# A change to a kernel

A Trainium2 kernel in raw Bass. Each change is traced through the code before it is run; then its result is given, and at the end why.

## The inputs

From the reference program:

~~~python
kernel_name = 'mk_macaron_d1_jaxref_r8_e4ce5d'
~~~

The reference program's inputs, by name, type and shape:

~~~text
L0_attn_x: float32 [2, 512, 256]
L0_attn_ln1_g: float32 [256]
L0_attn_ln1_b: float32 [256]
L0_attn_ln2_g: float32 [256]
L0_attn_ln2_b: float32 [256]
L0_attn_tm_decay: float32 [256]
L0_attn_tm_first: float32 [256]
L0_attn_tm_mk: float32 [1, 1, 256]
L0_attn_tm_mv: float32 [1, 1, 256]
L0_attn_tm_mr: float32 [1, 1, 256]
L0_attn_Wk: float32 [256, 256]
L0_attn_Wv: float32 [256, 256]
L0_attn_Wr: float32 [256, 256]
L0_attn_Wo: float32 [256, 256]
L0_attn_cm_mk: float32 [1, 1, 256]
L0_attn_cm_mr: float32 [1, 1, 256]
L0_attn_Wkey: float32 [1024, 256]
L0_attn_Wval: float32 [256, 1024]
L0_attn_Wcr: float32 [256, 256]
L0_ffn_router_w: float32 [8, 256]
L0_ffn_shared_gate: float32 [176, 256]
L0_ffn_shared_up: float32 [176, 256]
L0_ffn_shared_down: float32 [256, 176]
L0_ffn_w_gate: float32 [8, 176, 256]
L0_ffn_w_up: float32 [8, 176, 256]
L0_ffn_w_down: float32 [8, 256, 176]
~~~

## The kernel

This version passes the check below. Parts that the changes do not touch are left out, as marked.

~~~python
from contextlib import ExitStack
import concourse.bass as bass
import numpy as np
from concourse import mybir
B, S, H = 2, 512, 256
E, I, TOPK = 8, 176, 2
FF = 4 * H
P = 128
T = S // P
KH = H // P
EC = E * I // P
SC = 2
SR = I // SC
CC = EC + SC
MC = FF // P
GW = 104
ROUTER_AT = 96
LN_OF_PASS = [0, 1, 6, 7]
LN_OF_MIX = [2, 4]
LN_OF_CHAN = [3, 5]
BLOCK_OF_LN = [0, 1, 0, 0, 1, 1, 0, 1]
EPS = 1e-5
NO_HISTORY = -1e38
TINY = 1.1754944e-38
G1, B1, G2, B2, FIRST, MIX_R, MIX_K, MIX_V, CMIX_K, CMIX_R = range(10)
NVEC = 10
def expert_rows(c):
    first = c * P // I
    rows = min((first + 1) * I - c * P, P)
    return first, rows, (first + 1 if rows < P else None)
def ring_steps():
    def experts(j, lo, hi):
        return [("expert", j, c) for c in range(lo, hi)]
    def shared(j, s):
        return [("shared", j, s)]
    def mix(w, b):
        return [(w, b, 0)]
    def key(b, lo, hi):
        return [("key", b, i) for i in range(lo, hi)]
    return (experts(0, 0, 2) + shared(0, 0) + experts(0, 2, 5) + shared(0, 1) + experts(0, 5, 7) + shared(1, 0)
            + experts(0, 7, EC)
            + experts(1, 0, 9) + mix("r", 0) + experts(1, 9, 10) + mix("k", 0) + experts(1, 10, EC) + mix("v", 0)
            + shared(1, 1)
            + key(0, 0, 2) + mix("r", 1) + mix("k", 1) + mix("v", 1) + key(0, 2, 4)
            + key(1, 0, 3) + shared(2, 0) + key(1, 3, 4)
            + experts(2, 0, 4) + shared(2, 1) + experts(2, 4, 7) + shared(3, 0) + experts(2, 7, EC)
            + experts(3, 0, 6) + shared(3, 1) + experts(3, 6, EC))
RING = ring_steps()
STEP = {step: n for n, step in enumerate(RING)}
ACT_READS = {"shared": 1, "expert": 1, "r": 2, "k": 0, "v": 0, "key": 2}
DVE_READS = {"shared": 1, "expert": 1, "r": 0, "k": 2, "v": 2, "key": 0}
def act_reads(n):
    return sum(ACT_READS[kind] + (kind == "shared" and i == 0) for kind, _, i in RING[:n + 1])
def dve_reads(n):
    return sum(DVE_READS[kind] for kind, _, _ in RING[:n + 1])
def macaron_kernel(nc, x_d, expert_gu_d, expert_down_d, shared_gu_d, shared_down_d,
                   rkv_d, wo_d, cr_d, key_d, val_d, vec_d, ident_d, tie_d, out_d):
    f32, f32r, bf16 = mybir.dt.float32, mybir.dt.float32r, mybir.dt.bfloat16
    ALU, ACT, AX = mybir.AluOpType, mybir.ActivationFunctionType, mybir.AxisListType
    ctx = ExitStack()
    with ctx:
        def sb(name, shape, dt=f32):
            return ctx.enter_context(nc.sbuf_tensor(name, shape, dt))
        def sem(name):
            return ctx.enter_context(nc.semaphore(name))
# ... lines 66 to 82 left out
        X = sb("X", [P, B, T, H])
        X1 = sb("X1", [P, B, T, H])
        X2 = sb("X2", [P, B, T, H])
# ... lines 86 to 94 left out
        delta = sb("delta", [P, KH, S])
# ... lines 96 to 98 left out
        logitsT = sb("logitsT", [P, S])
        row_max = sb("row_max", [P, B, T])
        shifted = sb("shifted", [P, B, T, E])
        weight = sb("weight", [P, B, T, E])
        row_sum = sb("row_sum", [P, B, T])
        row_inv = sb("row_inv", [P, B, T])
        pair = sb("pair", [P, T, E, E])
# ... lines 106 to 110 left out
        inner = sb("inner", [P, EC, S], bf16)
# ... lines 112 to 116 left out
        sig_cr = sb("sig_cr", [P, T, H])
        silu = sb("silu", [P, MC, S])
        key_stage = mixed[:, 0:2, :, :].rearrange("p a k s -> p (a k s)")
        shared_gu = sig_r[:].rearrange("p k s -> p (k s)")[:, 0:SC * 2 * KH * GW]
        comb_all = silu[:].rearrange("p m s -> p (m s)").bitcast(bf16)[:, 0:EC * S].rearrange("p (c s) -> p c s", s=S)
        sig_f = cr_in[0:SR]
        rwkv = ww_rel
        bank = [ctx.enter_context(nc.psum_tensor(f"bank{n}", [P, S], f32)) for n in range(8)]
        OUT, TR = 4, 6
        def ring_bank(n, side):
            return bank[2 * side + n % 2]
        def tok(n, t):
            return bank[n + t // 2][:, (t % 2) * H:(t % 2 + 1) * H]
        def pair_of(buf, q):
            return buf[:, 2 * q:2 * q + 2, :].rearrange("p t h -> p (t h)")
        x_loaded = [sem(f"x_loaded{b}") for b in range(B)]
# ... lines 133 to 135 left out
        GROUPS = [(0, 2), (2, 5), (5, 8), (8, 11)]
# ... lines 137 to 154 left out
        soft_step = sem("soft_step")
        comb_ready = sem("comb_ready")
        dve_read_ring = sem("dve_read_ring")
# ... lines 158 to 160 left out
        delta_ready = sem("delta_ready")
        mixed_ready = sem("mixed_ready")
        key_in_ready = sem("key_in_ready")
        cr_in_ready = sem("cr_in_ready")
# ... lines 165 to 167 left out
        y_ready = sem("y_ready")
        chan_done = sem("chan_done")
# ... lines 170 to 172 left out
        hT_copied = sem("hT_copied")
        exp_ready = sem("exp_ready")
        combT_ready = sem("combT_ready")
        act_read_ring = sem("act_read_ring")
        e2_ready = sem("e2_ready")
        key_in_hi_ready = sem("key_in_hi_ready")
        sig_cr_ready = sem("sig_cr_ready")
        half_ready = sem("half_ready")
        rstd_ready = sem("rstd_ready")
# ... lines 182 to 186 left out
        x12_ready = sem("x12_ready")
# ... lines 188 to 194 left out
        val_step = sem("val_step")
        val_made = sem("val_made")
# ... lines 197 to 219 left out
        def _(pool):
            g = nc.gpsimd
            def inv_std(q):
                n = 2 if q in LN_OF_MIX else 1
                pool.wait_ge(var_ready, q + 1)
                g.tensor_tensor(rstd[:, q, 0:n, :], var_eps[:, q, 0:n, :], minus_half[:, 0:n, :],
                                ALU.pow).then_inc(rstd_ready, 1)
            firsts = [0]
            def broadcast_comb(j, lo=0, hi=EC):
                pool.wait_ge(combT_ready, j + 1)
                pool.wait_ge(rstd_ready, (2, 2, 8 if lo else 7, 8)[j])
                if j == 1:
                    pool.wait_ge(key_w_lo_ready, 4)
                if j == 2:
                    pool.wait_ge(x12_ready, B)
                for c in range(lo, hi):
                    if j > 0:
                        pool.wait_ge(inner_ready, (j - 1) * EC + c + 1)
                    low, rows, high = expert_rows(c)
                    def row(e):
                        return combT[32 * (e % 4):32 * (e % 4) + 1, e // 4, :]
                    if high is not None:
                        g.partition_broadcast(comb_all[:, c, :], row(high)).then_inc(bcast_first, 1)
                        firsts[0] += 1
                        pool.wait_ge(bcast_first, firsts[0])
                        g.partition_broadcast(comb_all[0:rows, c, :], row(low),
                                              channels=rows).then_inc(bcast_ready, 1)
                    else:
                        g.partition_broadcast(comb_all[:, c, :], row(low)).then_inc(bcast_ready, 1)
                    pool.wait_ge(bcast_ready, j * EC + c + 1)
# ... lines 250 to 260 left out
            def r_over_b(b):
                for k in range(KH):
                    pool.wait_ge(e2_ready, 4 * b + 2 * k + 2)
                    g.tensor_tensor(e2_inv[:, k, :], e2_inv[:, k, :], sig_r[:, k, :], ALU.mult).then_inc(gain_ready, 1)
            def add_x1(b):
                pool.wait_ge(normed_ready, T * (LN_OF_CHAN[b] + 1))
                g.tensor_tensor(X2[:, b], X1[:, b], X2[:, b], ALU.add).then_inc(x12_ready, 1)
            g.memset(minus_half[:, :, :], -0.5).then_inc(half_ready, 1)
            for n, (lo, hi) in enumerate(GROUPS):
                g.dma_start(expert_gu[:, lo:hi].rearrange("p c g k m -> p (c g k m)"),
                            expert_gu_d[:, lo:hi].rearrange("p c g k m -> p (c g k m)")).then_inc(gu_loaded[n], 16)
                if n == 0:
                    pool.wait_ge(half_ready, 1)
                    inv_std(0)
            g.dma_start(expert_down[:, :, :], expert_down_d).then_inc(down_loaded, 16)
            inv_std(1)
            broadcast_comb(0)
            split_key_weights()
            broadcast_comb(1)
            inv_std(2)
            r_over_b(0)
            inv_std(3)
            inv_std(4)
            add_x1(0)
            r_over_b(1)
            inv_std(5)
            inv_std(6)
            add_x1(1)
            broadcast_comb(2, 0, 2)
            inv_std(7)
            broadcast_comb(2, 2, EC)
            broadcast_comb(3)
        @block.scalar
        def _(act):
            a = nc.scalar.activation
            def filled(n, side):
                act.wait_ge(ring_filled, 2 * n + side + 1)
            def copy_actT(j):
                for k in range(KH):
                    act.wait_ge(transposed, KH * LN_OF_PASS[j] + k + 1)
                    a(actT_bf[:, j % 2, k, :], bank[TR + k][:, :], ACT.Copy).then_inc(actT_bf_ready, 1)
                for k in range(KH):
                    a(actT_hi[:, j % 2, k, :], bank[TR + k][:, :], ACT.Copy).then_inc(actT_copied, 1)
            def copy_hT(i, gain, offset):
                for k in range(KH):
                    act.wait_ge(transposed, KH * (i + 2) + k + 1)
                    if i in (1, 3):
                        act.wait_ge(mixed_ready, 3 * (i + 1))
                    if i == 2:
                        act.wait_ge(cr_in_ready, KH)
                    a(hT[:, k, 1:S + 1], bank[TR + k][:, :], ACT.Identity, bias=vec[:, offset, k:k + 1],
                      scale=vec[:, gain, k:k + 1]).then_inc(hT_copied, 1)
            def exp_logits(j):
                act.wait_ge(shift_ready, j + 1)
                a(weight[:, j % 2], shifted[:, j % 2], ACT.Exp).then_inc(exp_ready, 1)
            def copy_combT(j):
                act.wait_ge(combT_made, j + 1)
                if j:
                    act.wait_ge(bcast_ready, j * EC)
                a(combT[:].rearrange("p h s -> p (h s)"), bank[TR + 1][:, :].bitcast(bf16),
                  ACT.Copy).then_inc(combT_ready, 1)
            def expert(j, c):
                n = STEP["expert", j, c]
                filled(n, 0)
                a(sig_bf[:, n % 2, :], ring_bank(n, 0)[:, :], ACT.Sigmoid).then_inc(act_read_ring, 1)
            def shared(j, s):
                n = STEP["shared", j, s]
                filled(n, 0)
                if s == 0:
                    a(logitsT[ROUTER_AT:ROUTER_AT + E, :], ring_bank(n, 0)[ROUTER_AT:ROUTER_AT + E, :],
                      ACT.Copy).then_inc(act_read_ring, 1)
                a(sig_f[:, n % 2, :], ring_bank(n, 0)[0:SR, :], ACT.Sigmoid).then_inc(act_read_ring, 1)
            def r_sigmoid(b):
                n = STEP["r", b, 0]
                if b:
                    act.wait_ge(gain_ready, KH * b)
                for k in range(KH):
                    filled(n, k)
                    a(sig_r[:, k, :], ring_bank(n, k)[:, :], ACT.Sigmoid).then_inc(act_read_ring, 1)
# ... lines 340 to 345 left out
            def cr_sigmoid(b):
                for q in range(2):
                    act.wait_ge(cr_made, 2 * b + q + 1)
                    if b:
                        act.wait_ge(chan_done, 2 * b)
                    a(pair_of(sig_cr, q), bank[TR + q][:, :], ACT.Sigmoid).then_inc(sig_cr_ready, 1)
            def round_key_in(b):
                for k in range(KH):
                    act.wait_ge(key_in_ready, KH * b + k + 1)
                    a(actT_hi[:, b, k, :], key_in[:, k, :], ACT.Copy).then_inc(key_in_hi_ready, 1)
            def key(b, i):
                n = STEP["key", b, i]
                for side in range(2):
                    m = 2 * i + side
                    filled(n, side)
                    if b and m < MC - 1:
                        act.wait_ge(val_step, m + 1)
                    elif b:
                        act.wait_ge(val_made, 2)
                    a(silu[:, m, :], ring_bank(n, side)[:, :], ACT.Silu).then_inc(act_read_ring, 1)
            act.wait_ge(shared_loaded, 16)
            a(shared_gu_hi[:].rearrange("p s g k m -> p (s g k m)"), shared_gu, ACT.Copy).then_inc(shared_hi_ready, 1)
            def experts(j, lo, hi):
                for c in range(lo, hi):
                    expert(j, c)
# ... lines 371 to 376 left out
            copy_combT(0)
            experts(0, 5, 7)
            copy_actT(1)
            shared(1, 0)
            expert(0, 7)
            exp_logits(1)
            experts(0, 8, EC)
            copy_combT(1)
# ... lines 385 to 390 left out
            shared(1, 1)
            copy_hT(1, G2, B2)
            round_key_in(0)
            key(0, 0)
            cr_sigmoid(0)
            key(0, 1)
            copy_hT(2, G1, B1)
            r_sigmoid(1)
            k_exp(1)
            key(0, 2)
            key(0, 3)
            copy_hT(3, G2, B2)
            round_key_in(1)
            key(1, 0)
            cr_sigmoid(1)
            key(1, 1)
            key(1, 2)
            copy_actT(2)
            shared(2, 0)
            key(1, 3)
            exp_logits(2)
            copy_combT(2)
            experts(2, 0, 4)
            shared(2, 1)
            experts(2, 4, 6)
            copy_actT(3)
            expert(2, 6)
            shared(3, 0)
            expert(2, 7)
            exp_logits(3)
            experts(2, 8, EC)
            copy_combT(3)
# ... lines 423 to 426 left out
        def _(dve):
            v = nc.vector
            def filled(n, side):
                dve.wait_ge(ring_filled, 2 * n + side + 1)
            def take_stats(q, src, tiles=range(T)):
                b = BLOCK_OF_LN[q]
                for t in tiles:
                    v.bn_stats(stats[:, q, t, :], src[:, b, t, :]).then_inc(bn_done, 1)
                for t in tiles:
                    dve.wait_ge(bn_done, T * q + t + 1)
                    v.bn_aggr(mv[:, q, t, :], stats[:, q, t, :]).then_inc(aggr_done, 1)
            def finish_stats(q):
                dve.wait_ge(aggr_done, T * (q + 1))
                var = mv[:, q, :, 1]
                last = v.tensor_scalar(var_eps[:, q, 0, :], var, EPS, None, ALU.add)
                if q in LN_OF_MIX:
                    last = v.tensor_scalar(var_eps[:, q, 1, :], var, 1.0 + EPS, EPS * EPS, ALU.mult, ALU.add)
                last.then_inc(var_ready, 1)
            def norm(q, src):
                b = BLOCK_OF_LN[q]
                outer = 1 if q in LN_OF_MIX else 0
                dve.wait_ge(rstd_ready, q + 1)
                for t in range(T):
                    v.tensor_scalar(normed[:, b, t, :], src[:, b, t, :], mv[:, q, t, 0:1], rstd[:, q, outer, t:t + 1],
                                    ALU.subtract, ALU.mult).then_inc(normed_ready, 1)
            def keep_inner_norm(q):
                b = BLOCK_OF_LN[q]
                for t in range(T):
                    v.tensor_scalar(X2[:, b, t, :], X1[:, b, t, :], mv[:, q, t, 0:1], rstd[:, q, 0, t:t + 1],
                                    ALU.subtract, ALU.mult).then_inc(n2_ready, 1)
            def split_actT(j):
                for k in range(KH):
                    dve.wait_ge(actT_copied, KH * j + k + 1)
                    v.tensor_tensor(actT_lo[:, j % 2, k, :], bank[TR + k][:, :],
                                    actT_hi[:, j % 2, k, :].bitcast(f32), ALU.subtract).then_inc(actT_lo_ready, 1)
            def shift_logits(j):
                b = j % 2
                dve.wait_ge(logits_made, j + 1)
                logits = bank[TR][:, 0:T * E].rearrange("p (t e) -> p t e", e=E)
                v.tensor_reduce(row_max[:, b, :], logits, AX.X, ALU.max).then_inc(max_ready, 1)
                dve.wait_ge(max_ready, j + 1)
                v.tensor_tensor(shifted[:, b], logits, row_max[:, b, :].unsqueeze(2).broadcast_to([P, T, E]),
                                ALU.subtract).then_inc(shift_ready, 1)
            def combine_weights(j, parts=range(7)):
                b = j % 2
                w = weight[:, b]
                for part in parts:
                    if part == 0:
                        dve.wait_ge(exp_ready, j + 1)
                        v.tensor_reduce(row_sum[:, b, :], w, AX.X, ALU.add).then_inc(soft_step, 1)
                        continue
                    dve.wait_ge(soft_step, 6 * j + part)
                    if part == 1:
                        v.reciprocal(row_inv[:, b, :], row_sum[:, b, :]).then_inc(soft_step, 1)
                    if part == 2:
                        v.tensor_tensor(w, w, row_inv[:, b, :].unsqueeze(2).broadcast_to([P, T, E]),
                                        ALU.mult).then_inc(soft_step, 1)
                    if part == 3:
                        v.tensor_tensor(pair[:, :, :, :], w.unsqueeze(2).broadcast_to([P, T, E, E]),
                                        w.unsqueeze(3).broadcast_to([P, T, E, E]), ALU.subtract).then_inc(soft_step, 1)
                    if part == 4:
                        v.tensor_tensor(beats[:, :, :, :], pair[:, :, :, :],
                                        tie[:, :, :].unsqueeze(1).broadcast_to([P, T, E, E]),
                                        ALU.is_ge).then_inc(soft_step, 1)
                    if part == 5:
                        v.tensor_reduce(rank[:, :, :], beats[:, :, :, :], AX.X, ALU.add).then_inc(soft_step, 1)
                    if part == 6:
                        if j:
                            dve.wait_ge(combT_made, j)
                        v.scalar_tensor_tensor(comb[:, :, :, 0], rank[:, :, :], float(TOPK), w,
                                               ALU.is_lt, ALU.mult).then_inc(comb_ready, 1)
            def expert(j, c):
                n = STEP["expert", j, c]
                dve.wait_ge(act_read_ring, act_reads(n))
                filled(n, 1)
                v.tensor_tensor(inner[:, c, :], sig_bf[:, n % 2, :], ring_bank(n, 1)[:, :],
                                ALU.mult).then_inc(dve_read_ring, 1)
            def shared(j, s):
                n = STEP["shared", j, s]
                dve.wait_ge(act_read_ring, act_reads(n))
                filled(n, 1)
                v.tensor_tensor(shared_inner[:, j % 2, s, :], sig_f[:, n % 2, :], ring_bank(n, 1)[0:SR, :],
                                ALU.mult).then_inc(dve_read_ring, 1)
            def times_comb(j, lo, hi=None):
                for c in range(lo, lo + 1 if hi is None else hi):
                    dve.wait_ge(bcast_ready, j * EC + c + 1)
                    dve.wait_ge(dve_read_ring, dve_reads(STEP["expert", j, c]))
                    v.tensor_tensor(inner[:, c, :], inner[:, c, :], comb_all[:, c, :], ALU.mult).then_inc(inner_ready, 1)
            def finish_ffn(j, q):
                b = j % 2
                dve.wait_ge(down_made, 2 * j + q + 1)
                v.tensor_tensor(pair_of(normed[:, b], q), bank[OUT + q][:, :], pair_of(normed[:, b], q),
                                ALU.add).then_inc(ffn_sum, 1)
                dve.wait_ge(ffn_sum, 2 * j + q + 1)
                v.scalar_tensor_tensor(pair_of(X1[:, b], q), pair_of(normed[:, b], q), 0.5,
                                       pair_of(X[:, b], q), ALU.mult, ALU.add).then_inc(ffn_done, 1)
                dve.wait_ge(ffn_done, 2 * j + q + 1)
                if j < 2:
                    take_stats(LN_OF_MIX[j], X1, (2 * q, 2 * q + 1))
            deltas = [0]
            def take_delta():
                for k in range(KH):
                    deltas[0] += 1
                    dve.wait_ge(hT_copied, deltas[0])
                    v.tensor_tensor(delta[:, k, :], hT[:, k, 1:S + 1], hT[:, k, 0:S], ALU.subtract).then_inc(delta_ready, 1)
            def mix_into(dst, m, k):
                return v.scalar_tensor_tensor(dst, delta[:, k, :], vec[:, m, k:k + 1], hT[:, k, 0:S], ALU.mult, ALU.add)
            def mix(b, w):
                if b == 0 and w == 0:
                    dve.wait_ge(key_w_lo_ready, 4)
                if b:
                    dve.wait_ge(ring_filled, 2 * STEP["rkv"[w], b - 1, 0] + 2)
                for k in range(KH):
                    dve.wait_ge(delta_ready, KH * 2 * b + k + 1)
                    mix_into(mixed[:, w, k, :], (MIX_R, MIX_K, MIX_V)[w], k).then_inc(mixed_ready, 1)
            def key_part(b):
                n = STEP["k", b, 0]
                if b:
                    dve.wait_ge(wo_made, 2 * b)
                for k in range(KH):
                    filled(n, k)
                    v.tensor_scalar(ww_rel[:, k, :], ring_bank(n, k)[:, :], first_rel[:, k:k + 1], 0.0,
                                    ALU.add, ALU.min).then_inc(dve_read_ring, 1)
            def wkv_part(b):
                n = STEP["v", b, 0]
                for k in range(KH):
                    filled(n, k)
                    dve.wait_ge(e2_ready, 4 * b + 2 * k + 1)
                    v.tensor_tensor(e2[:, k, :], e2[:, k, :], ring_bank(n, k)[:, :], ALU.mult).then_inc(dve_read_ring, 1)
                for k in range(KH):
                    dve.wait_ge(dve_read_ring, dve_reads(n) - KH + k + 1)
                    dve.wait_ge(gain_ready, KH * b + k + 1)
                    v.tensor_tensor(rwkv[:, k, :], e2[:, k, :], e2_inv[:, k, :], ALU.mult).then_inc(rwkv_ready, 1)
            def add_time_mix(b):
                for q in range(2):
                    dve.wait_ge(wo_made, 2 * b + q + 1)
                    dve.wait_ge(n2_ready, T * (b + 1))
                    v.tensor_tensor(pair_of(X2[:, b], q), bank[TR + q][:, :], pair_of(X2[:, b], q),
                                    ALU.add).then_inc(x2_ready, 1)
                    dve.wait_ge(x2_ready, 2 * b + q + 1)
                    take_stats(LN_OF_CHAN[b], X2, (2 * q, 2 * q + 1))
            def mix_key(b):
                for k in range(KH):
                    dve.wait_ge(delta_ready, KH * (2 * b + 1) + k + 1)
                    mix_into(key_in[:, k, :], CMIX_K, k).then_inc(key_in_ready, 1)
            def mix_cr(b):
                if b:
                    dve.wait_ge(cr_made, 2 * b)
                for k in range(KH):
                    mix_into(cr_in[:, k, :], CMIX_R, k).then_inc(cr_in_ready, 1)
            def split_key_in(b):
                for k in range(KH):
                    dve.wait_ge(key_in_hi_ready, KH * b + k + 1)
                    v.tensor_tensor(actT_lo[:, b, k, :], key_in[:, k, :], actT_hi[:, b, k, :].bitcast(f32),
                                    ALU.subtract).then_inc(key_in_lo_ready, 1)
            def finish_chan(b):
                for q in range(2):
                    dve.wait_ge(val_made, 2 * b + q + 1)
                    dve.wait_ge(sig_cr_ready, 2 * b + q + 1)
                    s = pair_of(sig_cr, q)
                    v.tensor_tensor(s, s, bank[OUT + q][:, :], ALU.mult).then_inc(y_ready, 1)
                for q in range(2):
                    dve.wait_ge(y_ready, 2 * b + q + 1)
                    dve.wait_ge(x12_ready, b + 1)
                    v.tensor_tensor(pair_of(X[:, b], q), pair_of(sig_cr, q), pair_of(X2[:, b], q),
                                    ALU.add).then_inc(chan_done, 1)
                dve.wait_ge(chan_done, 2 * b + 2)
            def experts(j, lo, hi):
                for c in range(lo, hi):
                    expert(j, c)
# ... lines 597 to 617 left out
            shared(0, 0)
            shift_logits(0)
            expert(0, 2)
            combine_weights(0, (0,))
            expert(0, 3)
            combine_weights(0, (1, 2))
            expert(0, 4)
            combine_weights(0, (3, 4))
            shared(0, 1)
            combine_weights(0, (5, 6))
            experts(0, 5, 7)
            split_actT(1)
            shared(1, 0)
            times_comb(0, 0, 2)
            expert(0, 7)
            shift_logits(1)
            times_comb(0, 2)
            expert(0, 8)
            combine_weights(1, (0,))
            expert(0, 9)
            combine_weights(1, (1, 2))
            expert(0, 10)
            times_comb(0, 3, EC)
            combine_weights(1, (3, 4, 5, 6))
            finish_ffn(0, 0)
            finish_ffn(0, 1)
            finish_stats(2)
# ... lines 645 to 652 left out
            mix(0, 2)
            key_part(0)
            expert(1, 10)
            times_comb(1, 0, EC)
            keep_inner_norm(2)
            wkv_part(0)
            shared(1, 1)
            add_time_mix(0)
            finish_stats(3)
            norm(3, X2)
            finish_ffn(1, 0)
            take_delta()
            mix_key(0)
            mix_cr(0)
            split_key_in(0)
            finish_ffn(1, 1)
            finish_stats(4)
            norm(4, X1)
            keep_inner_norm(4)
            take_delta()
            mix(1, 0)
            mix(1, 1)
            mix(1, 2)
            key_part(1)
            wkv_part(1)
            add_time_mix(1)
            finish_stats(5)
            norm(5, X2)
            take_delta()
            mix_key(1)
            mix_cr(1)
            split_key_in(1)
            finish_chan(0)
            take_stats(6, X)
            finish_stats(6)
            norm(6, X)
            split_actT(2)
            shared(2, 0)
            shift_logits(2)
            combine_weights(2)
            finish_chan(1)
            expert(2, 0)
            take_stats(7, X)
            finish_stats(7)
            experts(2, 1, 3)
            norm(7, X)
            expert(2, 3)
            shared(2, 1)
            experts(2, 4, 7)
            split_actT(3)
            shared(3, 0)
            times_comb(2, 0, 2)
            expert(2, 7)
            shift_logits(3)
            expert(2, 8)
            combine_weights(3, (0,))
            expert(2, 9)
            combine_weights(3, (1, 2))
            expert(2, 10)
            times_comb(2, 2, EC)
            combine_weights(3, (3, 4, 5, 6))
            finish_ffn(2, 0)
            finish_ffn(2, 1)
            experts(3, 0, 6)
# ... lines 717 to 725 left out
        def _(pe):
# ... lines 727 to 733 left out
            def transpose_ln(q):
                b = BLOCK_OF_LN[q]
                if q in (1, 2, 7):
                    pe.wait_ge(shift_ready, {1: 1, 2: 2, 7: 3}[q])
                    pe.wait_ge(combT_ready, {1: 1, 2: 2, 7: 3}[q])
                if q in (3, 5):
                    pe.wait_ge(x2_ready, q - 1)
                if q in (4, 6):
                    pe.wait_ge(sig_cr_ready, q - 2)
                for k in range(KH):
                    for t in range(T):
                        if k == 0:
                            pe.wait_ge(normed_ready, T * q + t + 1)
                        last = nc.tensor.transpose(bank[TR + k][:, t * P:(t + 1) * P],
                                                   normed[:, b, t, k * P:(k + 1) * P], ident[:, :])
                    last.then_inc(transposed, 1)
            def transpose_logits(j):
                rows = slice(ROUTER_AT, ROUTER_AT + E)
                pe.wait_ge(act_read_ring, act_reads(STEP["shared", j, 0]) - 1)
                pe.wait_ge(actT_lo_ready, KH * (j + 1))
                for t in range(T):
                    last = nc.tensor.transpose(bank[TR][:, t * E:(t + 1) * E], logitsT[rows, t * P:(t + 1) * P],
                                               ident[rows, rows])
                last.then_inc(logits_made, 1)
            def transpose_comb(j):
                pe.wait_ge(comb_ready, j + 1)
                out = bank[TR + 1][:, :].bitcast(bf16)
                for h in range(2):
                    for t in range(T):
                        src = comb[:, t, 4 * h:4 * h + 4, :].rearrange("p e c -> p (e c)")
                        last = nc.tensor.transpose(out[:, h * S + t * P:h * S + (t + 1) * P], src, ident_bf[:, :])
                last.then_inc(combT_made, 1)
# ... lines 766 to 770 left out
            def expert(j, c):
                n = STEP["expert", j, c]
                ring_free(n)
                if j == 0 and c in [lo for lo, _ in GROUPS]:
                    pe.wait_ge(gu_loaded[[lo for lo, _ in GROUPS].index(c)], 16)
                pe.wait_ge(actT_bf_ready, KH * (j + 1))
                for side in range(2):
                    for k in range(KH):
                        last = mm(ring_bank(n, side)[:, :], expert_gu[:, c, side, k, :], actT_bf[:, j % 2, k, :],
                                  start=(k == 0), stop=(k == KH - 1))
                    last.then_inc(ring_filled, 1)
            def shared(j, s):
                n = STEP["shared", j, s]
                ring_free(n)
                pe.wait_ge(actT_lo_ready, KH * (j + 1))
                for side in range(2):
                    rows = GW if (s, side) == (0, 0) else SR
                    split_product(ring_bank(n, side)[0:rows, :],
                                  lambda k: shared_gu_hi[:, s, side, k, 0:rows], lambda k: shared_gu_lo[:, s, side, k, 0:rows],
                                  lambda k: actT_hi[:, j % 2, k, :], lambda k: actT_lo[:, j % 2, k, :],
                                  ).then_inc(ring_filled, 1)
            def down(j, q):
                if q == 0:
                    if j in (1, 3):
                        pe.wait_ge(ffn_sum, 2 * j)
                    if j == 2:
                        pe.wait_ge(y_ready, 2 * B)
                    if j == 0:
                        pe.wait_ge(down_loaded, 16)
                        pe.wait_ge(shared_down_loaded, 16)
                    pe.wait_ge(dve_read_ring, dve_reads(STEP["shared", j, 1]))
                for t in (2 * q, 2 * q + 1):
                    cols = slice(t * P, (t + 1) * P)
                    for s in range(SC):
                        mm(tok(OUT, t), shared_inner[:, j % 2, s, cols], shared_down[:, s, :], start=(s == 0), stop=False)
                    for c in range(EC):
                        if t == 0:
                            pe.wait_ge(inner_ready, j * EC + c + 1)
                        last = mm(tok(OUT, t), inner[:, c, cols], expert_down[:, c, :], start=False, stop=(c == EC - 1))
                last.then_inc(down_made, 1)
# ... lines 811 to 832 left out
            def chan_r(b):
                if b == 0:
                    pe.wait_ge(cr_loaded, 16)
                pe.wait_ge(cr_in_ready, KH * (b + 1))
                pe.wait_ge(hT_copied, KH * (2 * b + 2))
                for t in range(T):
                    for k in range(KH):
                        last = mm(tok(TR, t), cr_in[:, k, t * P:(t + 1) * P], cr_w[:, k, :],
                                  start=(k == 0), stop=(k == KH - 1))
                    if t % 2:
                        last.then_inc(cr_made, 1)
            def key(b, i):
                n = STEP["key", b, i]
                ring_free(n)
                if b == 0 and i == 0:
                    pe.wait_ge(key_w_lo_ready, 4)
                pe.wait_ge(key_in_lo_ready, KH * (b + 1))
                for side in range(2):
                    ms = slice((2 * i + side) * P, (2 * i + side + 1) * P)
                    split_product(ring_bank(n, side)[:, :], lambda k: key_hi[:, k, ms], lambda k: key_lo[:, k, ms],
                                  lambda k: actT_hi[:, b, k, :], lambda k: actT_lo[:, b, k, :]).then_inc(ring_filled, 1)
            def value(b, i):
                for m in (2 * i, 2 * i + 1):
                    pe.wait_ge(act_read_ring, act_reads(STEP["key", b, i]) - 1 + m % 2)
                    if m == 0:
                        if b == 0:
                            pe.wait_ge(val_loaded, 16)
                            pe.wait_ge(ffn_sum, 4)
                        else:
                            pe.wait_ge(y_ready, 2)
                    for t in range(T):
                        last = mm(tok(OUT, t), silu[:, m, t * P:(t + 1) * P], val_w[:, m, :],
                                  start=(m == 0 and t % 2 == 0), stop=(m == MC - 1), skip_group_check=True)
                        if m == MC - 1 and t == 1:
                            last.then_inc(val_made, 1)
                    last.then_inc(val_made if m == MC - 1 else val_step, 1)
            def experts(j, lo, hi):
                for c in range(lo, hi):
                    expert(j, c)
# ... lines 872 to 882 left out
            transpose_comb(0)
            expert(0, 6)
            transpose_ln(1)
            shared(1, 0)
            expert(0, 7)
            transpose_logits(1)
            experts(0, 8, EC)
            down(0, 0)
            transpose_comb(1)
            down(0, 1)
# ... lines 893 to 902 left out
            down(1, 0)
            transpose_ln(3)
            down(1, 1)
            key(0, 0)
            chan_r(0)
            key(0, 1)
            value(0, 0)
            transpose_ln(4)
# ... lines 911 to 916 left out
            value(0, 2)
            transpose_ln(5)
            value(0, 3)
            key(1, 0)
            chan_r(1)
            key(1, 1)
            value(1, 0)
            key(1, 2)
            value(1, 1)
            transpose_ln(6)
            shared(2, 0)
            key(1, 3)
            value(1, 2)
            transpose_logits(2)
            value(1, 3)
            transpose_comb(2)
            experts(2, 0, 4)
            shared(2, 1)
            experts(2, 4, 6)
            transpose_ln(7)
            expert(2, 6)
            shared(3, 0)
            expert(2, 7)
            transpose_logits(3)
            experts(2, 8, EC)
            down(2, 0)
            transpose_comb(3)
            down(2, 1)
# ... lines 945 to 949 left out
def _channels_first(w):
    w = np.ascontiguousarray(w.T)
    return np.ascontiguousarray(w.reshape(w.shape[0] // P, P, w.shape[1]).transpose(1, 0, 2))
def kernel(**inputs):
# ... lines 954 to 984 left out
    args = [nc.dram_tensor(n, v.shape, mybir.dt.from_np(v.dtype), kind="ExternalInput").ap() for n, v in arrays.items()]
    args.append(nc.dram_tensor("result", (B, S, H), mybir.dt.float32, kind="ExternalOutput").ap())
# ... lines 987 to 990 left out
~~~

## The check

Each version is built for the chip and then run in the instruction-level simulator with its race detector on. The run must end, and the outputs must be finite and agree with the reference within bounds. A version can fail by a data race, a semaphore race, a deadlock, NaN or inf, wrong values, a read of memory that it has not written, or a refusal by the build. The simulator fills memory that was never written with NaN and refuses most reads of bytes that still belong to an earlier tile.

## Change 1, to the kernel above

~~~diff
--- before.py
+++ after.py
@@ -37,18 +37,18 @@
         return [(w, b, 0)]
     def key(b, lo, hi):
         return [("key", b, i) for i in range(lo, hi)]
-    return (experts(0, 0, 2) + shared(0, 0) + experts(0, 2, 5) + shared(0, 1) + experts(0, 5, 7) + shared(1, 0)
-            + experts(0, 7, EC)
+    return (experts(0, 0, 2) + shared(0, 0) + experts(0, 2, 5) + shared(0, 1) + experts(0, 5, 8) + shared(1, 0)
+            + experts(0, 8, EC)
             + experts(1, 0, 9) + mix("r", 0) + experts(1, 9, 10) + mix("k", 0) + experts(1, 10, EC) + mix("v", 0)
             + shared(1, 1)
             + key(0, 0, 2) + mix("r", 1) + mix("k", 1) + mix("v", 1) + key(0, 2, 4)
-            + key(1, 0, 3) + shared(2, 0) + key(1, 3, 4)
-            + experts(2, 0, 4) + shared(2, 1) + experts(2, 4, 7) + shared(3, 0) + experts(2, 7, EC)
+            + key(1, 0, 4) + shared(2, 0)
+            + experts(2, 0, 4) + shared(2, 1) + experts(2, 4, 8) + shared(3, 0) + experts(2, 8, EC)
             + experts(3, 0, 6) + shared(3, 1) + experts(3, 6, EC))
 RING = ring_steps()
 STEP = {step: n for n, step in enumerate(RING)}
 ACT_READS = {"shared": 1, "expert": 1, "r": 2, "k": 0, "v": 0, "key": 2}
-DVE_READS = {"shared": 1, "expert": 1, "r": 0, "k": 2, "v": 2, "key": 0}
+DVE_READS = {"shared": 1, "expert": 1, "r": 0, "k": 2, "v": 2, "key": 2}
 def act_reads(n):
     return sum(ACT_READS[kind] + (kind == "shared" and i == 0) for kind, _, i in RING[:n + 1])
 def dve_reads(n):
@@ -99,6 +99,7 @@
         logitsT = sb("logitsT", [P, S])
         row_max = sb("row_max", [P, B, T])
         shifted = sb("shifted", [P, B, T, E])
+        sig_neg = sb("sig_neg", [P, B, T, E])
         weight = sb("weight", [P, B, T, E])
         row_sum = sb("row_sum", [P, B, T])
         row_inv = sb("row_inv", [P, B, T])
@@ -120,6 +121,7 @@
         shared_gu = sig_r[:].rearrange("p k s -> p (k s)")[:, 0:SC * 2 * KH * GW]
         comb_all = silu[:].rearrange("p m s -> p (m s)").bitcast(bf16)[:, 0:EC * S].rearrange("p (c s) -> p c s", s=S)
         sig_f = cr_in[0:SR]
+        sig_key = delta
         rwkv = ww_rel
         bank = [ctx.enter_context(nc.psum_tensor(f"bank{n}", [P, S], f32)) for n in range(8)]
         OUT, TR = 4, 6
@@ -225,9 +227,9 @@
                 g.tensor_tensor(rstd[:, q, 0:n, :], var_eps[:, q, 0:n, :], minus_half[:, 0:n, :],
                                 ALU.pow).then_inc(rstd_ready, 1)
             firsts = [0]
-            def broadcast_comb(j, lo=0, hi=EC):
+            def broadcast_comb(j, lo, hi, norms):
                 pool.wait_ge(combT_ready, j + 1)
-                pool.wait_ge(rstd_ready, (2, 2, 8 if lo else 7, 8)[j])
+                pool.wait_ge(rstd_ready, norms)
                 if j == 1:
                     pool.wait_ge(key_w_lo_ready, 4)
                 if j == 2:
@@ -274,10 +276,11 @@
                     inv_std(0)
             g.dma_start(expert_down[:, :, :], expert_down_d).then_inc(down_loaded, 16)
             inv_std(1)
-            broadcast_comb(0)
+            broadcast_comb(0, 0, EC, norms=2)
             split_key_weights()
-            broadcast_comb(1)
+            broadcast_comb(1, 0, 4, norms=2)
             inv_std(2)
+            broadcast_comb(1, 4, EC, norms=3)
             r_over_b(0)
             inv_std(3)
             inv_std(4)
@@ -286,10 +289,10 @@
             inv_std(5)
             inv_std(6)
             add_x1(1)
-            broadcast_comb(2, 0, 2)
+            broadcast_comb(2, 0, 2, norms=7)
             inv_std(7)
-            broadcast_comb(2, 2, EC)
-            broadcast_comb(3)
+            broadcast_comb(2, 2, EC, norms=8)
+            broadcast_comb(3, 0, EC, norms=8)
         @block.scalar
         def _(act):
             a = nc.scalar.activation
@@ -312,7 +315,8 @@
                       scale=vec[:, gain, k:k + 1]).then_inc(hT_copied, 1)
             def exp_logits(j):
                 act.wait_ge(shift_ready, j + 1)
-                a(weight[:, j % 2], shifted[:, j % 2], ACT.Exp).then_inc(exp_ready, 1)
+                a(sig_neg[:, j % 2], shifted[:, j % 2], ACT.Sigmoid, scale=-1.0)
+                a(weight[:, j % 2], shifted[:, j % 2], ACT.Sigmoid).then_inc(exp_ready, 1)
             def copy_combT(j):
                 act.wait_ge(combT_made, j + 1)
                 if j:
@@ -355,14 +359,13 @@
                     a(actT_hi[:, b, k, :], key_in[:, k, :], ACT.Copy).then_inc(key_in_hi_ready, 1)
             def key(b, i):
                 n = STEP["key", b, i]
+                if (b, i) > (0, 0):
+                    last = STEP[("key", b, i - 1) if i else ("key", b - 1, MC // 2 - 1)]
+                    act.wait_ge(dve_read_ring, dve_reads(last))
                 for side in range(2):
                     m = 2 * i + side
                     filled(n, side)
-                    if b and m < MC - 1:
-                        act.wait_ge(val_step, m + 1)
-                    elif b:
-                        act.wait_ge(val_made, 2)
-                    a(silu[:, m, :], ring_bank(n, side)[:, :], ACT.Silu).then_inc(act_read_ring, 1)
+                    a(sig_key[:, m % 2, :], ring_bank(n, side)[:, :], ACT.Sigmoid).then_inc(act_read_ring, 1)
             act.wait_ge(shared_loaded, 16)
             a(shared_gu_hi[:].rearrange("p s g k m -> p (s g k m)"), shared_gu, ACT.Copy).then_inc(shared_hi_ready, 1)
             def experts(j, lo, hi):
@@ -377,8 +380,8 @@
             copy_combT(0)
             experts(0, 5, 7)
             copy_actT(1)
+            expert(0, 7)
             shared(1, 0)
-            expert(0, 7)
             exp_logits(1)
             experts(0, 8, EC)
             copy_combT(1)
@@ -391,8 +394,8 @@
             shared(1, 1)
             copy_hT(1, G2, B2)
             round_key_in(0)
+            cr_sigmoid(0)
             key(0, 0)
-            cr_sigmoid(0)
             key(0, 1)
             copy_hT(2, G1, B1)
             r_sigmoid(1)
@@ -401,22 +404,21 @@
             key(0, 3)
             copy_hT(3, G2, B2)
             round_key_in(1)
+            cr_sigmoid(1)
             key(1, 0)
-            cr_sigmoid(1)
             key(1, 1)
             key(1, 2)
             copy_actT(2)
+            key(1, 3)
             shared(2, 0)
-            key(1, 3)
             exp_logits(2)
             copy_combT(2)
             experts(2, 0, 4)
             shared(2, 1)
-            experts(2, 4, 6)
+            experts(2, 4, 7)
             copy_actT(3)
-            expert(2, 6)
+            expert(2, 7)
             shared(3, 0)
-            expert(2, 7)
             exp_logits(3)
             experts(2, 8, EC)
             copy_combT(3)
@@ -428,6 +430,7 @@
             v = nc.vector
             def filled(n, side):
                 dve.wait_ge(ring_filled, 2 * n + side + 1)
+            PARTS = 9
             def take_stats(q, src, tiles=range(T)):
                 b = BLOCK_OF_LN[q]
                 for t in tiles:
@@ -467,30 +470,34 @@
                 dve.wait_ge(max_ready, j + 1)
                 v.tensor_tensor(shifted[:, b], logits, row_max[:, b, :].unsqueeze(2).broadcast_to([P, T, E]),
                                 ALU.subtract).then_inc(shift_ready, 1)
-            def combine_weights(j, parts=range(7)):
+            def combine_weights(j, lo, hi):
                 b = j % 2
                 w = weight[:, b]
-                for part in parts:
+                for part in range(lo, hi):
                     if part == 0:
                         dve.wait_ge(exp_ready, j + 1)
+                        v.reciprocal(sig_neg[:, b], sig_neg[:, b]).then_inc(soft_step, 1)
+                        continue
+                    dve.wait_ge(soft_step, (PARTS - 1) * j + part)
+                    if part == 1:
+                        v.tensor_tensor(w, w, sig_neg[:, b], ALU.mult).then_inc(soft_step, 1)
+                    if part == 2:
                         v.tensor_reduce(row_sum[:, b, :], w, AX.X, ALU.add).then_inc(soft_step, 1)
-                        continue
-                    dve.wait_ge(soft_step, 6 * j + part)
-                    if part == 1:
+                    if part == 3:
                         v.reciprocal(row_inv[:, b, :], row_sum[:, b, :]).then_inc(soft_step, 1)
-                    if part == 2:
+                    if part == 4:
                         v.tensor_tensor(w, w, row_inv[:, b, :].unsqueeze(2).broadcast_to([P, T, E]),
                                         ALU.mult).then_inc(soft_step, 1)
-                    if part == 3:
+                    if part == 5:
                         v.tensor_tensor(pair[:, :, :, :], w.unsqueeze(2).broadcast_to([P, T, E, E]),
                                         w.unsqueeze(3).broadcast_to([P, T, E, E]), ALU.subtract).then_inc(soft_step, 1)
-                    if part == 4:
+                    if part == 6:
                         v.tensor_tensor(beats[:, :, :, :], pair[:, :, :, :],
                                         tie[:, :, :].unsqueeze(1).broadcast_to([P, T, E, E]),
                                         ALU.is_ge).then_inc(soft_step, 1)
-                    if part == 5:
+                    if part == 7:
                         v.tensor_reduce(rank[:, :, :], beats[:, :, :, :], AX.X, ALU.add).then_inc(soft_step, 1)
-                    if part == 6:
+                    if part == 8:
                         if j:
                             dve.wait_ge(combT_made, j)
                         v.scalar_tensor_tensor(comb[:, :, :, 0], rank[:, :, :], float(TOPK), w,
@@ -579,18 +586,27 @@
                     dve.wait_ge(key_in_hi_ready, KH * b + k + 1)
                     v.tensor_tensor(actT_lo[:, b, k, :], key_in[:, k, :], actT_hi[:, b, k, :].bitcast(f32),
                                     ALU.subtract).then_inc(key_in_lo_ready, 1)
-            def finish_chan(b):
-                for q in range(2):
-                    dve.wait_ge(val_made, 2 * b + q + 1)
-                    dve.wait_ge(sig_cr_ready, 2 * b + q + 1)
-                    s = pair_of(sig_cr, q)
-                    v.tensor_tensor(s, s, bank[OUT + q][:, :], ALU.mult).then_inc(y_ready, 1)
-                for q in range(2):
-                    dve.wait_ge(y_ready, 2 * b + q + 1)
-                    dve.wait_ge(x12_ready, b + 1)
-                    v.tensor_tensor(pair_of(X[:, b], q), pair_of(sig_cr, q), pair_of(X2[:, b], q),
-                                    ALU.add).then_inc(chan_done, 1)
-                dve.wait_ge(chan_done, 2 * b + 2)
+            def key_silu(b, i):
+                n = STEP["key", b, i]
+                for side in range(2):
+                    m = 2 * i + side
+                    dve.wait_ge(act_read_ring, act_reads(n) - 1 + side)
+                    if b and m < MC - 1:
+                        dve.wait_ge(val_step, m + 1)
+                    elif b:
+                        dve.wait_ge(val_made, 2)
+                    v.tensor_tensor(silu[:, m, :], sig_key[:, side, :], ring_bank(n, side)[:, :],
+                                    ALU.mult).then_inc(dve_read_ring, 1)
+            def finish_chan(b, q):
+                dve.wait_ge(val_made, 2 * b + q + 1)
+                dve.wait_ge(sig_cr_ready, 2 * b + q + 1)
+                s = pair_of(sig_cr, q)
+                v.tensor_tensor(s, s, bank[OUT + q][:, :], ALU.mult).then_inc(y_ready, 1)
+                dve.wait_ge(y_ready, 2 * b + q + 1)
+                dve.wait_ge(x12_ready, b + 1)
+                v.tensor_tensor(pair_of(X[:, b], q), s, pair_of(X2[:, b], q), ALU.add).then_inc(chan_done, 1)
+                dve.wait_ge(chan_done, 2 * b + q + 1)
+                take_stats(LN_OF_PASS[2 + b], X, (2 * q, 2 * q + 1))
             def experts(j, lo, hi):
                 for c in range(lo, hi):
                     expert(j, c)
@@ -618,27 +634,27 @@
             shared(0, 0)
             shift_logits(0)
             expert(0, 2)
-            combine_weights(0, (0,))
+            combine_weights(0, 0, 2)
             expert(0, 3)
-            combine_weights(0, (1, 2))
+            combine_weights(0, 2, 4)
             expert(0, 4)
-            combine_weights(0, (3, 4))
+            combine_weights(0, 4, 6)
             shared(0, 1)
-            combine_weights(0, (5, 6))
+            combine_weights(0, 6, PARTS)
             experts(0, 5, 7)
             split_actT(1)
+            expert(0, 7)
             shared(1, 0)
             times_comb(0, 0, 2)
-            expert(0, 7)
             shift_logits(1)
+            expert(0, 8)
             times_comb(0, 2)
-            expert(0, 8)
-            combine_weights(1, (0,))
+            combine_weights(1, 0, 1)
             expert(0, 9)
-            combine_weights(1, (1, 2))
+            combine_weights(1, 1, 3)
             expert(0, 10)
             times_comb(0, 3, EC)
-            combine_weights(1, (3, 4, 5, 6))
+            combine_weights(1, 3, PARTS)
             finish_ffn(0, 0)
             finish_ffn(0, 1)
             finish_stats(2)
@@ -653,64 +669,73 @@
             mix(0, 2)
             key_part(0)
             expert(1, 10)
-            times_comb(1, 0, EC)
-            keep_inner_norm(2)
+            times_comb(1, 0, 5)
             wkv_part(0)
             shared(1, 1)
+            keep_inner_norm(2)
+            times_comb(1, 5, EC)
             add_time_mix(0)
             finish_stats(3)
             norm(3, X2)
             finish_ffn(1, 0)
             take_delta()
+            mix_cr(0)
             mix_key(0)
-            mix_cr(0)
             split_key_in(0)
             finish_ffn(1, 1)
             finish_stats(4)
+            key_silu(0, 0)
             norm(4, X1)
             keep_inner_norm(4)
+            key_silu(0, 1)
             take_delta()
             mix(1, 0)
             mix(1, 1)
             mix(1, 2)
             key_part(1)
             wkv_part(1)
+            key_silu(0, 2)
             add_time_mix(1)
             finish_stats(5)
+            key_silu(0, 3)
             norm(5, X2)
             take_delta()
+            mix_cr(1)
             mix_key(1)
-            mix_cr(1)
             split_key_in(1)
-            finish_chan(0)
-            take_stats(6, X)
+            finish_chan(0, 0)
+            finish_chan(0, 1)
             finish_stats(6)
+            key_silu(1, 0)
             norm(6, X)
+            key_silu(1, 1)
+            key_silu(1, 2)
             split_actT(2)
+            key_silu(1, 3)
             shared(2, 0)
             shift_logits(2)
-            combine_weights(2)
-            finish_chan(1)
+            combine_weights(2, 0, PARTS)
+            finish_chan(1, 0)
             expert(2, 0)
-            take_stats(7, X)
+            finish_chan(1, 1)
+            expert(2, 1)
             finish_stats(7)
-            experts(2, 1, 3)
+            experts(2, 2, 4)
             norm(7, X)
-            expert(2, 3)
             shared(2, 1)
             experts(2, 4, 7)
             split_actT(3)
+            expert(2, 7)
             shared(3, 0)
             times_comb(2, 0, 2)
-            expert(2, 7)
             shift_logits(3)
             expert(2, 8)
-            combine_weights(3, (0,))
+            combine_weights(3, 0, 1)
             expert(2, 9)
-            combine_weights(3, (1, 2))
+            combine_weights(3, 1, 3)
             expert(2, 10)
             times_comb(2, 2, EC)
-            combine_weights(3, (3, 4, 5, 6))
+            combine_weights(3, 3, PARTS)
             finish_ffn(2, 0)
             finish_ffn(2, 1)
             experts(3, 0, 6)
@@ -853,7 +878,7 @@
                                   lambda k: actT_hi[:, b, k, :], lambda k: actT_lo[:, b, k, :]).then_inc(ring_filled, 1)
             def value(b, i):
                 for m in (2 * i, 2 * i + 1):
-                    pe.wait_ge(act_read_ring, act_reads(STEP["key", b, i]) - 1 + m % 2)
+                    pe.wait_ge(dve_read_ring, dve_reads(STEP["key", b, i]) - 1 + m % 2)
                     if m == 0:
                         if b == 0:
                             pe.wait_ge(val_loaded, 16)
@@ -883,10 +908,11 @@
             transpose_comb(0)
             expert(0, 6)
             transpose_ln(1)
+            expert(0, 7)
             shared(1, 0)
-            expert(0, 7)
+            expert(0, 8)
             transpose_logits(1)
-            experts(0, 8, EC)
+            experts(0, 9, EC)
             down(0, 0)
             transpose_comb(1)
             down(0, 1)
@@ -903,8 +929,8 @@
             down(1, 0)
             transpose_ln(3)
             down(1, 1)
+            chan_r(0)
             key(0, 0)
-            chan_r(0)
             key(0, 1)
             value(0, 0)
             transpose_ln(4)
@@ -917,28 +943,28 @@
             value(0, 2)
             transpose_ln(5)
             value(0, 3)
+            chan_r(1)
             key(1, 0)
-            chan_r(1)
             key(1, 1)
             value(1, 0)
             key(1, 2)
+            transpose_ln(6)
+            key(1, 3)
             value(1, 1)
-            transpose_ln(6)
             shared(2, 0)
-            key(1, 3)
             value(1, 2)
             transpose_logits(2)
             value(1, 3)
             transpose_comb(2)
             experts(2, 0, 4)
             shared(2, 1)
-            experts(2, 4, 6)
+            experts(2, 4, 7)
             transpose_ln(7)
-            expert(2, 6)
+            expert(2, 7)
             shared(3, 0)
-            expert(2, 7)
+            expert(2, 8)
             transpose_logits(3)
-            experts(2, 8, EC)
+            experts(2, 9, EC)
             down(2, 0)
             transpose_comb(3)
             down(2, 1)
~~~

### Trace

1. The hunks in order.
 - `ring_steps`: shared(1,0), shared(3,0) and shared(2,0) each move one step later. `DVE_READS["key"]` goes 0 to 2.
 - New buffer `sig_neg` [P,B,T,E], and alias `sig_key = delta` ([P,2,512] f32).
 - Pool: `broadcast_comb(j, lo, hi, norms)`; pass 1 is split at c=4 around `inv_std(2)`.
 - ACT: `exp_logits` becomes two Sigmoids. `key` writes `sig_key` and waits on `dve_read_ring`. Calls are reordered, with `cr_sigmoid` before `key(b,0)`.
 - DVE: `combine_weights` has 9 parts on `soft_step`. `key_silu` is new, `finish_chan(b, q)` is per half and takes stats, and calls are reordered, with `mix_cr` before `mix_key`.
 - PE: `value` waits on `dve_read_ring`. `chan_r` comes before `key(b,0)`, and shared, transpose and expert calls are reordered.

2. Ring order. EC = 8*176/128 = 11. Around pass 0 the new ring is experts 5, 6, 7, then shared(1,0), then 8, 9, 10. ACT issues `experts(0, 5, 7)`, `expert(0, 7)`, `shared(1, 0)`; DVE does the same, and so does PE. The tail is key(1,0..3), shared(2,0), expert(2,0). ACT has `key(1, 3)` then `shared(2, 0)`, and DVE has `key_silu(1, 3)` then `shared(2, 0)`. The cumulative counts therefore match program order on all three engines. `ring_free`, `rkv` and `split_product` are left out and are not judged.

3. Softmax. Sigmoid(x)/Sigmoid(-x) = exp(x). `shifted` is at most 0, so `sig_neg` is at least 0.5 and its reciprocal is at most 2. No infinity arises. Parts 0 to 7 give 8 increments of `soft_step` per pass, and part p, from 1 on, waits for `8*j + p`. For j=1, part 1 waits for 9, which part 0 of pass 1 supplies. Only the second activation increments `exp_ready`; the Trainium skill describes the ScalarE queue as strict FIFO, and its update follows the first activation's work. The values hold.

4. Pool split. `broadcast_comb(1, 0, 4)` waits for `combT_ready` 2 and `inner_ready` 1..4. `inv_std(2)` waits for `var_ready` 3, from `finish_stats(2)` after `finish_ffn(0, 1)`. That needs down(0), whose inner products come from times_comb(0), fed by broadcasts already issued. `norms=3` is the count that `inv_std(2)` just produced. No cycle shows.

5. Does `sig_key` collide with `delta` across ACT and DVE? `key(0,0)` on ACT waits for `filled`, and PE fills only after `key_in_lo_ready` 2. `split_key_in(0)` follows both mixes on DVE. Before the next `take_delta`, DVE has issued `key_silu(0, 1)`, which waited for ACT's write. ACT `key(0,2)` waits for a fill behind v of block 1 in the ring, whose operand is `mixed`; the wait inside `rkv` is not printed. `key_silu(0, 3)` precedes the last `take_delta`, and `key(1,0)` needs `key_in_lo_ready` 4. Within the keys, `dve_reads(last)` protects the reuse of both halves.

6. `silu` against `comb_all`. The bf16 view takes 11*512*2 = 11264 bytes, that is chunks 0..5. `key_silu(0,0)` is behind `times_comb(1, 5, EC)` in DVE order, and that read waited for all broadcasts. For b=1, chunk 0 waits `val_step` 1, chunk 6 waits 7, and chunk 7 waits `val_made` 2, which are the b=0 counts. Pass 2 broadcasts wait for `combT_ready` 3, behind `transpose_comb(2)`, which follows `value(1, 3)` on PE. Closed.

7. Cyclic waits near block 1. PE `value(1, 0)` needs `key_silu(1, 0)`, which needs only `key(1,0)` on ACT and `val_step` 1. `transpose_ln(6)` needs `norm(6)`, directly after `key_silu(1, 0)`. PE `key(1, 3)` comes after it, and `key_silu(1, 1)` and `(1, 2)` do not need it. ACT `key(1, 3)` waits for `key_silu(1, 2)`, which stands before `split_actT(2)`. `cr_sigmoid(1)` waits for `chan_done` 2 from `finish_chan(0, 1)`, whose own waits are on b=0. No cycle is printed.

8. Does `mix_cr`, moved ahead of `mix_key`, still have its input ordered? DVE now runs `take_delta()`, `mix_cr(0)`, `mix_key(0)`. `take_delta` writes `delta[:, k, :]` and increments `delta_ready`, reaching 3 and 4 for this call in block 0. The body of `mix_cr(0)` is only `mix_into(cr_in[:, k, :], CMIX_R, k)`: its sole wait, `cr_made`, sits under `if b`. `mix_into` reads `delta[:, k, :]`. The wait `delta_ready, KH * (2 * b + 1) + k + 1` (3, 4) lives in `mix_key`, which used to come first and covered `mix_cr` too. Now it is met only after `mix_cr` has been issued.

9. Can anything else order that read? Both instructions are on DVE. The sequence is write delta[0], write delta[1], read delta[0], read delta[1], with no wait after the writes. The `hT_copied` waits inside `take_delta` precede the writes and concern ACT. The Trainium skill's VectorE page states that the drain does not make a same-engine read-after-write safe, and that AWS's compiler treats it as needing a semaphore. It reports that one intervening DVE op removed the staleness measured there, and here one op lies between each write and its read; that is an observation about timing, not an ordering that a race detector can use. In block 1, `cr_made` 2 comes from `chan_r(0)`, long finished, so `delta_ready` 7 and 8 are unwaited as well.

10. Other added same-engine reads. `finish_chan` waits for `y_ready` before reading `s`, and for `chan_done` before `take_stats`. The reordered `mix_cr` is the sole printed read after write without a wait.

11. Weighing. The ring counts, the softmax values, the aliases and the cross-engine waits come out consistent in printed lines. The unordered read of `delta` by `mix_cr(0)` after `take_delta` is present on every schedule, and is first met in block 0's channel mix. The forecast is a data race on `delta`.

Verdict before the run: it fails with a data race (chance of passing: 8 in 100).

### Result

The version failed with a data race.

~~~text
RaceCondition: Single-core race (core 0)
READ(delta) without proper synchronization with prior op WRITE(delta) which is DVE instruction #164, but this READ is only synchronized with DVE instructions through #161.
Prior Instruction I-932 : DVE TensorTensor wait:S[hT_copied]>=3 out=[dt.float32@delta_set:[[1024, 128], [1, 512]]] in=[dt.float32@hT_set+1:[[1026, 128], [1, 512]], dt.float32@hT_set:[[1026, 128], [1, 512]]] op=AluOpType.subtract  update:S[delta_ready]++1
Current Instruction I-935 : DVE TensorScalarPtr out=[dt.float32@cr_in_set:[[1024, 128], [1, 512]]] in=[dt.float32@delta_set:[[1024, 128], [1, 512]], dt.float32@vec_set+18:[[20, 128], [1, 1]], dt.float32@hT_set:[[1026, 128], [1, 512]]] op0=AluOpType.mult reverse0=False op1=AluOpType.add reverse1=False apply_transpose=False is_tensor_scalar_addr=False is_scalar_tensor_tensor=True is_tensor_tensor_scan=False negate_second_output=False  update:S[cr_in_ready]++1
~~~

## Trying a fix

Steps 8 and 9 found this fault: I-932 is the second subtract of `take_delta()`, DVE #164, and I-935 is the second `mix_cr(0)` read of `delta`, synchronized only through #161. A repair must put the `delta_ready` wait in `mix_cr` for both blocks, before each read.

~~~diff
--- before.py
+++ after.py
@@ -581,4 +581,5 @@
                     dve.wait_ge(cr_made, 2 * b)
                 for k in range(KH):
+                    dve.wait_ge(delta_ready, KH * (2 * b + 1) + k + 1)
                     mix_into(cr_in[:, k, :], CMIX_R, k).then_inc(cr_in_ready, 1)
             def split_key_in(b):
~~~

The waits are for 3 and 4 in block 0 and 7 and 8 in block 1, counts that the preceding `take_delta()` on DVE supplies, so no cycle arises. `copy_hT(2)` waits only for `cr_in_ready`, yet `round_key_in(0)` before it on ACT already waited for `mix_key(0)`, so `hT` stays safe. The remaining risk is a fault that the early stop hid, likely around the left-out `ring_free` and `rkv`. A pass is expected. Chance of passing: 86 in 100.

The patched version failed with a data race.

~~~text
RaceCondition: Single-core race (core 0)
WRITE(delta) without proper synchronization with prior op READ(delta) which is DVE instruction #190, but this WRITE is only synchronized with DVE instructions through #185.
Prior Instruction I-975 : DVE TensorTensor wait:S[act_read_ring]>=33 out=[dt.float32@silu_set+1024:[[4096, 128], [1, 512]]] in=[dt.float32@delta_set:[[1024, 128], [1, 512]], dt.float32@bank0_set:[[512, 128], [1, 512]]] op=AluOpType.mult  update:S[dve_read_ring]++1
Current Instruction I-979 : DVE TensorTensor wait:S[hT_copied]>=5 out=[dt.float32@delta_set:[[1024, 128], [1, 512]]] in=[dt.float32@hT_set+1:[[1026, 128], [1, 512]], dt.float32@hT_set:[[1026, 128], [1, 512]]] op=AluOpType.subtract  update:S[delta_ready]++1
~~~

### A second try, on top of the first

The first cause was right and its race is gone; another race that it hid now shows. I-975, DVE #190, is side 0 of `key_silu(0, 1)`: it writes `silu` at 1024 and reads `delta` through `sig_key = delta`. I-979 is the first write of the next `take_delta()`, synchronized only through #185. Its `hT_copied` wait for 5 covers older DVE work, not this read, and DVE order alone is not accepted. The new alias together with `key_silu` set this off. Step 5 missed that the key read itself must be waited for. The last `take_delta()`, behind `key_silu(0, 3)`, has the same slip. Each needs the `dve_read_ring` count of its preceding key step, waited for at the call, since the earlier two calls follow no key read.

~~~diff
--- before.py
+++ after.py
@@ -690,4 +690,5 @@
             keep_inner_norm(4)
             key_silu(0, 1)
+            dve.wait_ge(dve_read_ring, dve_reads(STEP["key", 0, 1]))
             take_delta()
             mix(1, 0)
@@ -701,4 +702,5 @@
             key_silu(0, 3)
             norm(5, X2)
+            dve.wait_ge(dve_read_ring, dve_reads(STEP["key", 0, 3]))
             take_delta()
             mix_cr(1)
~~~

Each count includes both sides of the named key step, so both halves of `delta` are free before they are rewritten. DVE has already issued exactly those increments in ring order, so neither wait can close a cycle. Other DVE rewrites, of `silu`, `sig_cr` and the softmax buffers, have printed waits that lead back to their readers. The risk left lies in `key(0, 2)` on ACT, which likely relies on `rkv` waiting for `mixed_ready`, and in later steps not yet reached. Chance of passing: 84 in 100.

The patched version passed the check.

The run confirms the three added waits as a set for the check; the patched version was not run on a chip. They cure both races and keep the new order and the alias, but the third wait is not needed for either. Each `dve_read_ring` wait holds k=0 for side 1 too, where one count less would do.

In try 1, "second subtract" and "second `mix_cr(0)` read" are false: `delta_set` without offset and `vec_set+18` mean k=0, the first of each. Its "waits only for `cr_in_ready`" omits `transposed`. Its "must" is too strong, since putting `mix_key` first again would also restore the order. In try 2, it is false that the last `take_delta()` has the same slip and that each call needs a wait. There `norm(5, X2)` stands between `key_silu(0, 3)` and `take_delta()`, and the wait `hT_copied` 7 leads back through `transposed` 11 to `normed_ready` 24, the end of `norm(5, X2)`, which is later on DVE than the key reads. The second message counts in this way: its #185 is the last instruction of `norm(4, X1)`, and `key_silu(0, 1)` comes after that. Both forecasts guessed at left-out lines.

## Why change 1 failed

Two rules decide the case. For the read after write, the Trainium skill's VectorE page says that the drain does not make it safe even on one engine, and that AWS's compiler treats it as needing a semaphore. Before the change `mix_key` ran first, and its `delta_ready` waits covered `mix_cr` too. Block 1 had lost the same cover.

The second run adds that the race detector also wants a write after a read ordered by a wait, even when both are on DVE. Before the change the only DVE reads of `delta` were those of `mix_into`. `copy_hT` on ACT waited for `mixed_ready` or `cr_in_ready`, so the `hT_copied` waits inside `take_delta()` led back to those reads. The alias added the reads of `key_silu`, which increment `dve_read_ring`. For the third `take_delta()`, no wait led back to the reads of `key_silu(0, 1)`, since they follow `norm(4, X1)` on DVE. The fourth was covered, since `norm(5, X2)` follows `key_silu(0, 3)`.

Harm on a chip is unclear for both. The page measured stale reads between consecutive ops and says that one intervening DVE op removed them. One op lies between each write and its read in `mix_cr(0)`, which is an observation and no guarantee. The write after a read was seen only in the simulator.

The trace in hindsight. Steps 8 and 9 decided the first race, with the right pair and counts. Step 5 missed the second: it took the issue of `key_silu(0, 1)` and `key_silu(0, 3)` before the next `take_delta()` as enough, and step 11 called the aliases consistent. Step 10 searched reads after writes and passed over writes after reads.

Step 7 has one false count: `key_silu(1, 0)` "needs only `key(1,0)` on ACT and `val_step` 1". Its side 1 waits for `val_step` 2 as well; no cycle follows.

Step 3 inferred completion from a FIFO queue for the first Sigmoid. The patched version keeps that line, so the checker accepts it; the chip stays open. The pass also settles the softmax, ring and Pool-split doubts for the check.

Step 5 rested partly on the unprinted `rkv`. The patched version keeps `sig_key` on `delta`, so with the added waits the check accepts that alias, the ACT write in `key(0, 2)` included.

To carry over. When two DVE calls that read the same buffer are swapped, check whether the call now first carries its own wait on the producer's semaphore, since the wait may stand only in the call that used to precede it. When an alias gives a buffer a new compute reader, check, even when the write is on the same engine, that some wait before the next write leads back to that reader, directly or through a later compute instruction of the reader's engine (on the same engine an explicit drain between the two serves too).
